# A change to a kernel

A Trainium2 kernel in raw Bass. Each change is traced through the code before it is run; then its result is given, and at the end why.

## The inputs

From the reference program:

~~~python
kernel_name = 'mk_adaln_attn_ffn_d1_seqx_r4_448bc6'
~~~

The reference program's inputs, by name, type and shape:

~~~text
x: float32 [32, 64, 1024]
itok_B_3_7: int32 [32]
itok_B_6_15: int32 [32]
L0_cond_weight: float32 [8, 1024, 1024]
L0_attn_w_qkv: float32 [3072, 1024]
L0_attn_q_ln_w: float32 [1024]
L0_attn_q_ln_b: float32 [1024]
L0_attn_k_ln_w: float32 [1024]
L0_attn_k_ln_b: float32 [1024]
L0_attn_w_out: float32 [1024, 1024]
L0_cond2_base_weight: float32 [1024, 1024]
L0_cond2_base_bias: float32 [1024]
L0_cond2_lora_A_w: float32 [32, 16, 1024]
L0_cond2_lora_B_w: float32 [32, 1024, 16]
L0_ffn_W: float32 [1024, 1024]
L0_ffn_b: float32 [1024]
L0_ffn_A: float32 [64, 1024]
L0_ffn_B: float32 [1024, 64]
L0_ffn_gate_w: float32 [4, 1024]
L0_ffn_gate_b: float32 [4]
~~~

## The kernel

This version passes the check below. Parts that the changes do not touch are left out, as marked.

~~~python
from contextlib import ExitStack
from functools import partial
import numpy as np
import concourse.bass as bass
from concourse import mybir
ALU = mybir.AluOpType
ACT = mybir.ActivationFunctionType
AX_X = mybir.AxisListType.X
F32 = mybir.dt.float32
F32R = mybir.dt.float32r
I32 = mybir.dt.int32
P = 128
# ... lines 13 to 15 left out
QUARTERS = 4
RAW_SLOTS = 6
Q, K, V, O, G, F = range(6)
def adaln_attention_ffn(nc, x, ids_expert, ids_lora, w_cond, w_qkv, q_w, q_b, k_w, k_b, w_out,
                        w_base, b_base, lora_a, lora_b, w_ffn, b_ffn, ffn_a, ffn_b, gate_w, gate_b, out):
    B, S, D = x.shape
    E = w_cond.shape[0]
    KC = D // P
    NT = B * S // P
    PAIRS = NT // 2
    HEADS = 32
    DH = D // HEADS
    QO = D // QUARTERS
    OB = QO // P
    HC = KC // 2
    SQ = 32
    NB = P // SQ
# ... lines 33 to 35 left out
    RANK = lora_a.shape[1]
    N_LORA = lora_a.shape[0]
    MAXR = ffn_a.shape[0]
    NG = gate_w.shape[0]
    AG = MAXR + NG
# ... lines 41 to 51 stand in the diff
    SLOPES = [float(np.float32(1.0) / np.float32(2.0) ** np.float32((h + 1) * 8.0 / HEADS)) for h in range(HEADS)]
    x_rows = x.rearrange("b s d -> (b s) d").rearrange("(t p) d -> t p d", p=P)
    out_rows = out.rearrange("b s d -> (b s) d").rearrange("(t p) d -> t p d", p=P)
    wc_rows = w_cond.rearrange("e (q ob p) (h i) -> q h e ob p i", q=QUARTERS, p=P, h=2)
    wq_rows = w_qkv[0:D, :].rearrange("(o p) (h i) -> o h p i", p=P, h=2)
    x_halves = x.rearrange("b s d -> (b s) d").rearrange("(t p) (h i) -> t h p i", p=P, h=2)
    w_rows = {Q: w_qkv[0:D, :], K: w_qkv[D:2 * D, :], V: w_qkv[2 * D:3 * D, :], O: w_out, G: w_ffn}
# ... lines 59 to 61 left out
    def dram(name, chunked):
        return nc.dram_tensor(name, (NT, P, KC, P) if chunked else (NT, P, D), F32).ap()
# ... lines 64 to 70 left out
    with ExitStack() as ctx:
        def sb(name, shape, dt=F32, scope=ctx):
            return scope.enter_context(nc.sbuf_tensor(name, shape, dt))
        def sem(name):
            return ctx.enter_context(nc.semaphore(name))
        def sem2(name):
            return [sem(f"{name}{u}") for u in range(2)]
        ident = sb("ident", [P, P])
        ids_sb = sb("ids_sb", [1, 2 * B], I32)
        ids_pack = sb("ids_pack", [1, B // PACK], I32)
        ln_cols = sb("ln_cols", [P, 4, KC * NB])
        eps_col = sb("eps_col", [P, 1])
        bn_st = sb("bn_st", [P, 2, 6])
# ... lines 84 to 95 stand in the diff
        c_part = sb("c_part", [P, NT, QO], F32, cond)
        wc_raw = sb("wc_raw", [P, RAW_SLOTS, HC, P], F32, cond)
        c_sum = sb("c_sum", [P, 2, QO], F32, cond)
        cT_sb = sb("cT_sb", [P, 2, OB, P], F32, cond)
        c_low = sb("c_low", [S, 2 * QO], F32, cond)
        cond.close()
        early = ExitStack()
        w0_hi = sb("w0_hi", [P, KC, D], F32R, early)
        w0_lo = sb("w0_lo", [P, KC, D], F32R, early)
        alibi = sb("alibi", [P, HEADS, S], F32, early)
        early.close()
# ... lines 107 to 122 stand in the diff
        act_hi = sb("act_hi", [P, 2, KC, P], F32R)
        act_lo = sb("act_lo", [P, 2, KC, P], F32R)
        nat = sb("nat", [P, 2, D])
        until_o = ExitStack()
        aux = sb("aux", [P, 2, D], F32, until_o)
        tr_sb = sb("tr_sb", [P, 2, KC, P], F32, until_o)
# ... lines 129 to 141 stand in the diff
        bias_col = sb("bias_col", [P, KC + 1], F32, combine)
        bias_add = sb("bias_add", [P, KC + 1], F32, combine)
        bias_part = sb("bias_part", [P, KC], F32, combine)
# ... lines 145 to 151 stand in the diff
        ffn_b_nat = w_raw[:, :].rearrange("p (k n) -> p k n", k=KC)
        fb_hi, fb_lo = wg_hi, wg_lo
        def bank(name):
            return ctx.enter_context(nc.psum_tensor(name, [P, 512], F32))
        acc = [bank("acc0"), bank("acc1")]
        wps = [bank("wps0"), bank("wps1")]
        xps = [bank(f"xps{n}") for n in range(4)]
        acc3 = [acc[0], acc[1], wps[0]]
        ids_packed = sem("ids_packed")
        ids_in, ident_ready, cols_in, cols_scaled, consts_ready = (
            sem(n) for n in ("ids_in", "ident_ready", "cols_in", "cols_scaled", "consts_ready"))
        x_loaded, xT_stored, xT_loaded = ([sem(f"{n}{r}") for r in range(3)] for n in ("x_loaded", "xT_stored", "xT_loaded"))
        x_turned = sem("x_turned")
        x_copied = sem2("x_copied")
        wc_loaded = [sem(f"wc_loaded{r}") for r in range(RAW_SLOTS)]
        wc_turned, wc_hi_ready, wc_lo_ready = (sem(n) for n in ("wc_turned", "wc_hi_ready", "wc_lo_ready"))
# ... lines 168 to 170 left out
        w_loaded = sem("w_loaded")
        w_turned, w_hi_ready, w_lo_ready = (sem2(n) for n in ("w_turned", "w_hi_ready", "w_lo_ready"))
        act_loaded, act_hi_ready, act_lo_ready = (sem2(n) for n in ("act_loaded", "act_hi_ready", "act_lo_ready"))
        acc_done = [sem2(f"acc_done{c}_") for c in range(3)]
        acc_free = [sem(f"acc_free{c}") for c in range(3)]
        stats_step, var_ready, std_ready, ln_scaled = (sem(n) for n in ("stats_step", "var_ready", "std_ready", "ln_scaled"))
        nat_ready, turned, tr_ready, tr_stored = (sem2(n) for n in ("nat_ready", "turned", "tr_ready", "tr_stored"))
        q_loaded, k_loaded, scores_done, scores_biased, max_ready, shifted, exp_ready, sum_ready, rsum_ready, probs_ready, pT_done = (
            sem(n) for n in ("q_loaded", "k_loaded", "scores_done", "scores_biased", "max_ready", "shifted",
                             "exp_ready", "sum_ready", "rsum_ready", "probs_ready", "pT_done"))
        pT_ready, pT_used = sem2("pT_ready"), sem2("pT_used")
        alibi_step, v_spread = sem("alibi_step"), sem("v_spread")
        res_loaded, out_stored = (sem2(n) for n in ("res_loaded", "out_stored"))
        mask_ready, bb_in, wb_loaded, bias_cleared, bias_add_in, bias_step, bias_col_ready, bias_stored, bias_row_in = (
            sem(n) for n in ("mask_ready", "bb_in", "wb_loaded", "bias_cleared", "bias_add_in", "bias_step",
                             "bias_col_ready", "bias_stored", "bias_row_in"))
# ... lines 187 to 193 stand in the diff
        from_one_pe = [*turned, *c_turned, *pT_used]
        from_one_act = [*cT_ready, *tr_ready, *pT_ready]
        from_one_dve = [*acc_free, scores_biased]
        from_one_sp = [*cT_stored, *tr_stored, *out_stored]
# ... lines 198 to 211 left out
        def wc_blocks(i):
# ... lines 213 to 215 left out
            first = NT * (n + 1) + (2 * t if t < 2 else t + 2)
# ... lines 217 to 253 left out
        def over_combine(eng, main, tail):
            for t in range(GT):
                main(t, t // 2, t % 2)
                if t == 0:
                    tail(O, NT - 1, PAIRS - 1, 1)
        def over_last(eng, main, tail):
# ... lines 260 to 265 left out
            with eng.Fori(0, PAIRS - 2) as j:
                pair(j)
            pair(PAIRS - 2)
            main(NT - 1, PAIRS - 1, 1)
            tail(NT - 2, PAIRS - 1, 0)
            tail(NT - 1, PAIRS - 1, 1)
        def uses(p, i):
            return PAIRS * min(p, G) + (GT // 2 if p == F else 0) + i
        def tiles_before(p):
            return NT * min(p, G) + (GT if p == F else 0)
        def acts_in(p, i, u):
            last = GT if p == F else 2 * i + u if p == G else -1
            adapters = sum(t % 2 == u and t <= last for t in ADAPTER_TILES)
# ... lines 279 to 284 stand in the diff
            return 4 * blocks(p, b) + (1 if isinstance(b, int) and b == KC else 4)
        block = ctx.enter_context(nc.Block())
        @block.sync
        def _(sp):
# ... lines 289 to 291 left out
            def load_columns(n):
                with nc.allow_non_contiguous_dma(reason="layer norm weights by square"):
                    for a in range(NB):
                        sp.dma_start(ln_cols[a * SQ:(a + 1) * SQ, n, :],
                                     (q_w, q_b, k_w, k_b)[n].rearrange("(m j) -> j m", j=SQ)).then_inc(cols_in, 16)
            def load_squares(dst, rows, loaded):
                for b, part in enumerate(rows):
                    sp.dma_start(dst[b * SQ:(b + 1) * SQ, :].rearrange("i (k a j) -> i k a j", k=KC, a=NB), part).then_inc(loaded, 16)
# ... lines 300 to 327 left out
            def step(i):
# ... lines 329 to 345 left out
            def load_w(p, b):
                if not (p == K and isinstance(b, int) and b == 0):
                    sp.wait_ge(w_turned[1], blocks(p, b))
                if isinstance(b, int) and b == KC:
                    sp.dma_start(w_raw[0:MAXR, :], ffn_a).then_inc(w_loaded, 16)
                    sp.dma_start(w_raw[MAXR:AG, :], gate_w).then_inc(w_loaded, 16)
                elif p == O:
                    for g in range(4):
                        src = w_out.rearrange("n (c g d) -> n g c d", g=4, d=DH)[bass.ds(b * P, P), g, :, :]
                        sp.dma_start(w_raw[:, g * KC * DH:(g + 1) * KC * DH].rearrange("p (c d) -> p c d", d=DH), src).then_inc(w_loaded, 16)
                else:
                    squares = w_rows[p][bass.ds(b * P, P), :].rearrange("(a i) (k b j) -> b i k a j", i=SQ, k=KC, j=SQ)
# ... lines 358 to 365 stand in the diff
                if p == O:
                    sp.wait_ge(tr_stored[u], 16 * (uses(V, i) + 1) + 1)
                if p == F:
                    sp.wait_ge(tr_stored[u], 16 * (uses(O, i) + 1) + 1)
                if p == G:
                    if t in COLUMN_TILES:
                        sp.dma_start(act_raw[:, u, :, :], base_cols[COLUMN_TILES[t], :, :, :]).then_inc(act_loaded[u], 16)
                        return
                    for n in range(P // RANK):
                        adapter = sp.value_load(ids_sb[0:1, bass.ds(B + P // RANK * ADAPTER_TILES[t] + n, 1)], min_val=0, max_val=N_LORA - 1)
                        sp.dma_start(act_raw[:, u, :, n * RANK:(n + 1) * RANK],
                                     lora_b_rows[bass.ds(adapter, 1), :, :, :].rearrange("a p o r -> p (a o) r")).then_inc(act_loaded[u], 16)
                    return
                if p == F:
                    load_squares(act_raw[:, u, :, :].rearrange("p k n -> p (k n)"), turned_tile(tr_d[O], t), act_loaded[u])
                    return
                sp.dma_start(act_raw[:, u, :, :].rearrange("p k n -> p (k n)"),
                             act_src[p][bass.ds(t, 1), :, :, :].rearrange("a p k n -> p (a k n)")).then_inc(act_loaded[u], 16)
            def turned_tile(src, t):
                squares = src[bass.ds(t, 1), :, :].rearrange("o (a j) (k b i) -> b j (o k) a i", j=SQ, k=KC, i=SQ)
# ... lines 386 to 392 stand in the diff
                    for b in range(NB):
                        sp.dma_start(la_sq[b * SQ + s * RANK:b * SQ + (s + 1) * RANK, :, :], squares[b, :, :, :]).then_inc(la_loaded[s], 16)
            def load_lora_rows(t, i, u):
                if isinstance(t, int) and t < 2:
                    sp.wait_ge(g_stored, 16 * LT)
                    if t == 1:
                        sp.wait_ge(acc_done[2][1], GT // 2)
                else:
                    sp.wait_ge(acc_done[2][u], GT // 2 + i)
                for n in range(4):
                    sp.dma_start(gl_st[n * R2:(n + 1) * R2, 1 - u, :].bitcast(F32),
# ... lines 404 to 447 left out
            def main_combine(t, i, u):
# ... lines 449 to 489 left out
            def tail(p, t, i, u):
                sp.wait_ge(tr_ready[u], uses(p, i) + 2)
                dst = (tr_d[p][bass.ds(t, 1), :, :, :].rearrange("a p k n -> p (a k n)") if p == V
# ... lines 493 to 521 left out
        def _(pe):
            start(pe, from_one_pe)
            pe.wait_ge(ident_ready, 2)
            def turn_x(i):
# ... lines 526 to 530 left out
                for k in range(HC):
                    last = nc.tensor.transpose(xps[2 + u][:, k * P:(k + 1) * P], x_in[:, i % 3, k, :], ident[:, :])
                last.then_inc(x_turned, 1)
            def turn_block(g):
# ... lines 535 to 537 left out
                for k in range(HC):
                    last = nc.tensor.transpose(wc_bank(g)[:, k * P:(k + 1) * P], wc_raw[:, g % RAW_SLOTS, k, :], ident[:, :])
                last.then_inc(wc_turned, 1)
            def turn_c(i):
# ... lines 542 to 545 left out
                for ob in range(OB):
                    last = nc.tensor.transpose(wps[0][:, u * QO + ob * P:u * QO + (ob + 1) * P], c_sum[:, u, ob * P:(ob + 1) * P], ident[:, :])
                last.then_inc(c_turned[u], 1)
            def expert_products(i, s, packed):
# ... lines 550 to 553 left out
                for k in range(HC):
                    for a in range(2):
                        last = nc.tensor.matmul(acc[u][:, s * QO:(s + 1) * QO], x_st[:, i % 3, k, s, :, :].rearrange("p a n -> p (a n)"),
# ... lines 557 to 560 left out
            def step(i):
# ... lines 562 to 578 left out
            for g in range(NT):
# ... lines 580 to 582 left out
                if g == NT // 2:
                    pe.wait_ge(ids_packed, PACK)
                    packs = [pe.value_load(ids_pack[0:1, n:n + 1], min_val=0, max_val=E ** PACK - 1) for n in range(B // PACK)]
            over_steps(step, turn_c)
            pe.wait_ge(wc_lo_ready, NT * (PASSES + 1))
            pe.wait_ge(c_summed, 2 * STEPS)
            def turn_w(p, b):
                rows = AG if isinstance(b, int) and b == KC else P
                extra = 16 if rows == AG else 0
                pe.wait_ge(w_loaded, 16 * loads(p, b) + extra)
                raw = w_raw[0:rows, :]
                for h in range(2):
                    pe.wait_ge(w_lo_ready[h], blocks(p, b))
                    for k in range(4):
# ... lines 597 to 610 stand in the diff
                for h in range(2):
                    pe.wait_ge(w_lo_ready[h], blocks(p + 1, 1 if p == G else 0))
            def turn_ffn_b():
                for w in range(2):
                    pe.wait_ge(fb_loaded[w], 16)
                    pe.wait_ge(tr_ready[w], uses(O, PAIRS) + 1)
                for r in range(2):
# ... lines 618 to 627 stand in the diff
                if isinstance(t, int) and t == 0:
                    for w in range(2):
                        pe.wait_ge(tr_ready[w], uses(V, 0) + 1)
# ... lines 631 to 634 left out
                for half in range(2):
                    if half and not (isinstance(t, int) and t == 0):
                        pe.wait_ge(tr_ready[1 - u], uses(V, i + u) + 1)
                    for c in range(KC):
                        for g in (2 * half, 2 * half + 1):
                            rows = slice(DH * g, DH * g + DH)
                            for s in range(2):
                                last = nc.tensor.matmul(xps[g][s * S:(s + 1) * S, c * S:(c + 1) * S],
# ... lines 643 to 646 left out
            def turn_probs(t, g):
                pe.wait_ge(probs_ready, 4 * t + g + 1)
                pe.wait_ge(pT_ready[g % 2], 2 * t + g // 2 + 1)
                for n in range(4):
                    h = 8 * g + 2 * n
                    last = nc.tensor.transpose(xps[g % 2][:, n * P:(n + 1) * P],
# ... lines 653 to 658 left out
            def products(p, u, c, dst, cols, close, between=nothing):
                done = 0
                for k in range(KC):
                    for n, (a, w) in enumerate(((act_hi, w_hi[p]), (act_hi, w_lo[p]), (act_lo, w_hi[p]))):
                        last = nc.tensor.matmul(dst, a[:, u, k, :], w[:, k, cols], start=(k == 0 and n == 0),
                                                stop=(close and k == KC - 1 and n == 2))
                        done += 1
                        if done % 2 == 0:
                            between(done // 2 - 1)
                return last
            def main(p, t, i, u):
# ... lines 670 to 678 left out
                for c in range(2):
# ... lines 680 to 683 left out
                    between = partial(turn_early, late[0]) if late and c else nothing
                    products(p, u, c, acc[c][:, :], slice(c * 512, (c + 1) * 512), True, between).then_inc(acc_done[c][u], 1)
            def main_combine(t, i, u):
# ... lines 687 to 691 left out
                for c in range(3):
                    pe.wait_ge(acc_free[c], (NT * G if c < 2 else 0) + t + 1)
                    first, end = (max(c * FCH, min((c + 1) * FCH, AG + m * P)) for m in (n, n + 1))
                    plain = t not in COLUMN_TILES or first == end
                    last = products(G, u, c, acc3[c][:, 0:FCH], slice(c * FCH, (c + 1) * FCH), True)
                    if not plain:
                        last = nc.tensor.matmul(acc3[c][:, first - c * FCH:end - c * FCH], ident_r[:, :],
                                                ident_r[:, first - AG - n * P:end - AG - n * P],
                                                start=False, stop=True, skip_group_check=True)
                    last.then_inc(acc_done[c][u], 1)
                    if t == GT - 1 and c == 1:
                        turn_ffn_b()
# ... lines 704 to 734 stand in the diff
            def tail(p, t, i, u):
                if p == V:
                    pe.wait_ge(v_spread, t + 1)
                    pe.wait_ge(tr_ready[1 - u], uses(V, i + u) + 1)
                    def weigh_v(g):
                        pe.wait_ge(pT_ready[g % 2], 2 * t + g // 2 + 2)
                        for s in range(2):
                            for n in range(4):
                                hp = 4 * g + n
                                col = hp // 2 % 4 * P + s * S
                                last = nc.tensor.matmul(xps[2 + hp // 8][S * (hp % 2):S * (hp % 2) + S, col:col + S],
                                                        v_bd[:, s, hp, :], pT_sb[:, g % 2, n, s * S:(s + 1) * S], start=True, stop=True)
                        last.then_inc(pT_used[g % 2] if g < 3 else turned[u], 1)
                    for g in range(4):
                        if g > 0 and g < 3:
                            turn_probs(t, g + 1)
                        weigh_v(g)
# ... lines 752 to 758 stand in the diff
            start(act, from_one_act)
            act.wait_ge(consts_ready, 1)
            def copy_c(i):
# ... lines 762 to 764 left out
                nc.scalar.activation(cT_sb[:, u, :, :].rearrange("p o n -> p (o n)"), wps[0][:, u * QO:(u + 1) * QO], ACT.Copy).then_inc(cT_ready[u], 1)
            def block_hi(g):
# ... lines 767 to 770 left out
                nc.scalar.activation(wc_place(g)[0], wc_bank(g)[:, :].rearrange("p (k n) -> p k n", k=HC), ACT.Copy).then_inc(wc_hi_ready, 1)
# ... lines 772 to 792 left out
            def step(i):
# ... lines 794 to 803 left out
            def split_w(p, b):
                last_block = isinstance(b, int) and b == KC
                n, off = (AG, 0) if last_block else (P, AG if p == G else 0)
# ... lines 807 to 809 left out
                for h in range(2):
                    act.wait_ge(w_turned[h], blocks(p, b) + 1)
                    cols = slice(0, AG) if last_block else bass.ds(off + b * P, P)
# ... lines 813 to 828 left out
            def exponentials(t, groups):
                for g in groups:
                    act.wait_ge(shifted, 4 * t + g + 1)
                    part = scores[:, 8 * g:8 * g + 8, :]
# ... lines 833 to 852 left out
            def main_combine(t, i, u):
                if t + 1 < GT:
                    split_act(G, t + 1, i + u, 1 - u)
                else:
                    split_act(F, 0, 0, 0)
                for c in range(3):
                    act.wait_ge(acc_done[c][u], (uses(G, 0) if c < 2 else 0) + i + 1)
                    part = slice(c * FCH, (c + 1) * FCH)
                    if t in ADAPTER_TILES and c == 0:
                        if ADAPTER_TILES[t] == 0:
                            for w in range(2):
# ... lines 864 to 871 stand in the diff
                    nc.scalar.activation(fb_hi[:, 0, r * 512:(r + 1) * 512], xps[2 + r][:, :], ACT.Copy).then_inc(fb_hi_ready, 1)
# ... lines 873 to 878 stand in the diff
                act.wait_ge(acc_free[2], GT + t + 1)
                nc.scalar.activation(aT_st[:, :], wps[1][:, 0:P], ACT.Copy).then_inc(aT_ready, 1)
            def prep(p, b):
                split_w(p + 1, b)
            def tail(p, t, i, u):
                if p != V:
# ... lines 885 to 888 left out
                act.wait_ge(tr_stored[1 - u], 16 * uses(p, i + u) + 1)
                for h in range(2):
                    last = nc.scalar.activation(tr_sb[:, 1, 4 * h:4 * h + 4, :].rearrange("p k n -> p (k n)"), xps[2 + h][:, :], ACT.Copy)
                last.then_inc(tr_ready[u], 1)
            def mid(p, t, i, u):
# ... lines 894 to 902 left out
                for s in range(2):
                    pairs = v_bd[:, s, :, :].rearrange("p (g m) d -> p g m d", g=4)
                    for two in range(2):
                        last = nc.scalar.activation(pairs[two * S:(two + 1) * S, :, :, two * DH:(two + 1) * DH],
# ... lines 907 to 921 left out
        def _(dve):
# ... lines 923 to 929 left out
            def block_lo(g):
                dve.wait_ge(wc_hi_ready, g + 1)
                hi, lo = wc_place(g)
# ... lines 933 to 947 left out
            def add_halves(i, s):
                q, h, t, u = place(i)
                dve.wait_ge(c_low_ready, i + 1)
                if h:
                    dve.wait_ge(c_turned[u], c_tiles(i) + 1)
                    dst = c_sum[s * S:(s + 1) * S, u, :]
                else:
                    if q:
                        dve.wait_ge(c_ready[u], c_tiles(i) - PAIRS + 1)
                    dst = c_part[s * S:(s + 1) * S, t, :]
# ... lines 958 to 961 left out
            def step(i):
# ... lines 963 to 982 left out
            def split_w(p, b):
                last_block = isinstance(b, int) and b == KC
                n, off = (AG, 0) if last_block else (P, AG if p == G else 0)
                for h in range(2):
                    dve.wait_ge(w_hi_ready[h], blocks(p, b) + 1)
                    cols = slice(0, AG) if last_block else bass.ds(off + b * P, P)
# ... lines 989 to 991 left out
            def clip_v(t, i, u, c):
# ... lines 993 to 996 left out
                dve.wait_ge(acc_done[c][u], uses(V, i) + 1)
                nc.vector.tensor_scalar(v_nat[:, c * 512:(c + 1) * 512], acc[c][:, :], CLIP, -CLIP, ALU.min, ALU.max).then_inc(acc_free[c], 1)
            def bias_max(t, g):
                n, part = 4 * t + g, scores[:, 8 * g:8 * g + 8, :]
                dve.wait_ge(scores_done, n + 1)
                nc.vector.tensor_tensor(part, xps[g][:, :].rearrange("p (h k) -> p h k", k=S), alibi[:, 8 * g:8 * g + 8, :], ALU.add).then_inc(scores_biased, 1)
                dve.wait_ge(scores_biased, n + 2)
                nc.vector.tensor_reduce(smax[:, 8 * g:8 * g + 8], part, AX_X, ALU.max).then_inc(max_ready, 1)
            def normalize(t, g):
                n, part = 4 * t + g, scores[:, 8 * g:8 * g + 8, :]
                dve.wait_ge(exp_ready, n + 1)
                nc.vector.tensor_reduce(ssum[:, 8 * g:8 * g + 8], part, AX_X, ALU.add).then_inc(sum_ready, 1)
                dve.wait_ge(sum_ready, n + 1)
                nc.vector.reciprocal(smax[:, 8 * g:8 * g + 8], ssum[:, 8 * g:8 * g + 8]).then_inc(rsum_ready, 1)
                dve.wait_ge(rsum_ready, n + 1)
                nc.vector.tensor_tensor(part, part, smax[:, 8 * g:8 * g + 8].unsqueeze(2).to_broadcast([P, 8, S]), ALU.mult).then_inc(probs_ready, 1)
            def softmax(t, clip):
# ... lines 1014 to 1019 stand in the diff
                normalize(t, 0)
                bias_max(t, 2)
# ... lines 1022 to 1027 left out
            def turn_out(p, i, u):
                dve.wait_ge(tr_stored[u], 16 * uses(p, i) + 1)
                nc.vector.transpose(tr_sb[:, u, :, :].rearrange("p k n -> p (k n)"), nat[:, u, :]).then_inc(turned[u], 1)
                if p == O:
                    dve.wait_ge(turned[u], uses(p, i) + 2)
                    dve.sem_inc(tr_ready[u], 1)
# ... lines 1034 to 1038 left out
            def main(p, t, i, u):
# ... lines 1040 to 1083 left out
                if p == O:
# ... lines 1085 to 1088 left out
                    for c in range(2):
                        dve.wait_ge(acc_done[c][u], uses(p, i) + 1)
                        part = (slice(None), u, slice(c * 512, (c + 1) * 512))
# ... lines 1092 to 1094 left out
                    for c in range(2):
                        dve.wait_ge(acc_free[c], NT * O + t + 2)
                    turn_out(p, i, u)
            def base_bias(b):
                n = AG if b == KC else P
                dve.wait_ge(wb_loaded, 16 * (b + 1) + (16 if b == KC else 0))
                nc.vector.tensor_tensor(nat[0:n, 0, :], w_raw[0:n, :], bb_row[0:n, :], ALU.mult).then_inc(bias_step, 1)
                dve.wait_ge(bias_step, 3 * b + 1)
                nc.vector.tensor_reduce(bias_part[0:n, :], nat[0:n, 0, :].rearrange("p (k n) -> p k n", k=KC), AX_X, ALU.add).then_inc(bias_step, 1)
                dve.wait_ge(bias_step, 3 * b + 2)
                nc.vector.tensor_reduce(bias_col[0:n, b:b + 1], bias_part[0:n, :], AX_X, ALU.add).then_inc(bias_step, 1)
            def main_combine(t, i, u):
                if t == 0:
                    nc.vector.memset(bias_col[:, :], 0.0).then_inc(bias_cleared, 1)
                    nc.vector.memset(bias_add[:, :], 0.0).then_inc(bias_cleared, 1)
# ... lines 1110 to 1117 stand in the diff
                    dve.wait_ge(bias_cleared, 2)
                    for w in range(2):
# ... lines 1120 to 1171 stand in the diff
                nc.vector.tensor_scalar(gate[:, 1, :], ag[:, MAXR:AG], gate[:, 0, 0:1], None, ALU.subtract).then_inc(gate_step, 1)
                dve.wait_ge(gate_exp, t + 1)
                nc.vector.tensor_scalar(gate[:, 3, :], gate[:, 2, :], 1.0, None, ALU.is_lt).then_inc(gate_step, 1)
                dve.wait_ge(gate_step, n + 3)
                nc.vector.tensor_tensor(gate[:, 4, 0:1], gate[:, 3, 0:1], gate[:, 3, 1:2], ALU.mult).then_inc(gate_step, 1)
                dve.wait_ge(gate_step, n + 4)
                nc.vector.tensor_tensor(gate[:, 5, 0:1], gate[:, 4, 0:1], gate[:, 3, 2:3], ALU.mult).then_inc(gate_step, 1)
                dve.wait_ge(gate_step, n + 5)
                nc.vector.tensor_copy(a_msk[:, 0:8], ag[:, 0:8])
                nc.vector.tensor_scalar(a_msk[:, 8:16], ag[:, 8:16], gate[:, 3, 0:1], None, ALU.mult)
                nc.vector.tensor_scalar(a_msk[:, 16:32], ag[:, 16:32], gate[:, 4, 0:1], None, ALU.mult)
                nc.vector.tensor_scalar(a_msk[:, 32:64], ag[:, 32:64], gate[:, 5, 0:1], None, ALU.mult).then_inc(gate_step, 1)
                dve.wait_ge(gate_step, n + 6)
                dve.wait_ge(aT_done, t)
                nc.vector.tensor_copy(a_parts[:, 0, :].bitcast(F32R), a_msk[:, :]).then_inc(a_ready, 1)
                dve.wait_ge(a_ready, 2 * t + 1)
                nc.vector.tensor_tensor(a_parts[:, 1, :].bitcast(F32R), a_msk[:, :], a_parts[:, 0, :], ALU.subtract).then_inc(a_ready, 1)
            def prep(p, b):
                if p == O and not (isinstance(b, int) and b == KC):
# ... lines 1191 to 1198 stand in the diff
        def _(pool):
            nc.gpsimd.memset(ident[:, :], 0.0).then_inc(ident_ready, 1)
            nc.gpsimd.memset(eps_col[:, :], LN_EPS).then_inc(consts_ready, 1)
# ... lines 1202 to 1214 stand in the diff
                    return
                pool.wait_ge(c_summed, 2 * i + 2)
                nc.gpsimd.tensor_tensor(c_sum[:, u, :], c_sum[:, u, :], c_part[:, t, :], ALU.add).then_inc(c_ready[u], 1)
            over_steps(add_parts, nothing)
            def split_act(p, i, u):
                pool.wait_ge(act_hi_ready[u], uses(p, i) + 1)
                nc.gpsimd.tensor_tensor(act_lo[:, u, :, :], act_raw[:, u, :, :], act_hi[:, u, :, :].bitcast(F32), ALU.subtract).then_inc(act_lo_ready[u], 1)
            def build_alibi(part):
                if part == 0:
# ... lines 1224 to 1233 left out
                else:
# ... lines 1235 to 1237 left out
                    nc.gpsimd.affine_select(out=rows, in_=rows, compare_op=ALU.is_ge, fill=MASKED, base=0,
                                            pattern=[[0, HEADS], [-1, S]], channel_multiplier=1).then_inc(alibi_step, 1)
                    pool.wait_ge(alibi_step, HEADS + 4 + s)
            def shift(t):
                for g in range(4):
                    part = scores[:, 8 * g:8 * g + 8, :]
                    pool.wait_ge(max_ready, 4 * t + g + 1)
                    nc.gpsimd.tensor_tensor(part, part, smax[:, 8 * g:8 * g + 8].unsqueeze(2).to_broadcast([P, 8, S]), ALU.subtract).then_inc(shifted, 1)
# ... lines 1246 to 1258 left out
                    build_alibi({0: 3, NT - 3: 4}[t])
            def main_combine(t, i, u):
                if t + 1 < GT:
# ... lines 1262 to 1267 stand in the diff
            pool.wait_ge(xs_lo_ready, STEPS)
            over_phases(pool, nothing, main, nothing, nothing, nothing)
            over_combine(pool, main_combine, nothing)
            over_last(pool, main_last, nothing)
# ... lines 1272 to 1290 left out
~~~

## The check

Each version is built for the chip and then run in the instruction-level simulator with its race detector on. The run must end, and the outputs must be finite and agree with the reference within bounds. A version can fail by a data race, a semaphore race, a deadlock, NaN or inf, wrong values, a read of memory that it has not written, or a refusal by the build. The simulator fills memory that was never written with NaN and refuses most reads of bytes that still belong to an earlier tile.

## Change 1, to the kernel above

~~~diff
--- before.py
+++ after.py
@@ -41,11 +41,12 @@
     R2 = 2 * RANK
     FCH = (D + AG) // 3
     FW = D + AG
+    FX = R2 + FW
     LT = B * RANK // P
     GT = KC + LT
     ADAPTER_TILES = {2 + 2 * a: a for a in range(LT)}
     COLUMN_TILES = {t: n for n, t in enumerate(t for t in range(GT) if t not in ADAPTER_TILES)}
-    assert S * 2 == P and FCH * 3 == D + AG and 4 * R2 == P and 2 * MAXR == P and NG == 4
+    assert R2 <= KC * P // 32 and HEADS <= KC * P // 32 and S * 2 == P and FCH * 3 == D + AG and 4 * R2 == P and 2 * MAXR == P and NG == 4
     assert OB == 2 and E * OB == NT and KC == 2 * HC
     assert D % 512 == 0 and NT % 2 == 0 and HEADS * S == 2048
     SCALE = float(DH) ** -0.5
@@ -84,12 +85,11 @@
         mean_var = sb("mean_var", [P, 2])
         std_rstd = sb("std_rstd", [P, 2])
         wait_pad = sb("wait_pad", [P, 1])
-        seq_mask = sb("seq_mask", [R2, P])
         w_raw = sb("w_raw", [P, D])
         cond = ExitStack()
         wc = [sb(f"wc{h}", [P, E, HC, 2, QO], F32R, cond) for h in range(2)]
         x_st = sb("x_st", [P, 3, HC, 2, 2, S], F32R, cond)
-        over_w = sb("over_w", [P, 2 * KC * (D + FW) + HEADS * S - 4 * E * HC * QO - 3 * HC * 2 * P], F32, cond)
+        over_w = sb("over_w", [P, 2 * KC * (D + FX) + HEADS * S - 4 * E * HC * QO - 3 * HC * 2 * P], F32, cond)
         x_in = sb("x_in", [P, 3, HC, P], F32, cond)
         over_act = sb("over_act", [P, 5 * D - 3 * HC * P], F32, cond)
         x_tr = sb("x_tr", [P, 3, HC, P], F32, cond)
@@ -107,16 +107,15 @@
         wg_hi = sb("wg_hi", [P, KC, FW], F32R)
         wg_lo = sb("wg_lo", [P, KC, FW], F32R)
         la_T = sb("la_T", [P, KC, R2])
-        u_seq = sb("u_seq", [R2, P])
         u_st = sb("u_st", [P, P], F32R)
         ag = sb("ag", [P, AG])
         a_msk = sb("a_msk", [P, MAXR])
         a_parts = sb("a_parts", [P, 2, MAXR])
         aT_st = sb("aT_st", [P, P], F32R)
         gate = sb("gate", [P, 8, NG])
-        over_alibi = sb("over_alibi", [P, 2 * KC * D + HEADS * S - (2 * KC * FW + KC * R2 + 3 * P + AG + 3 * MAXR + 8 * NG)])
-        w1_hi = sb("w1_hi", [P, KC, FW], F32R)
-        w1_lo = sb("w1_lo", [P, KC, FW], F32R)
+        over_alibi = sb("over_alibi", [P, 2 * KC * D + HEADS * S - (2 * KC * FW + KC * R2 + 2 * P + AG + 3 * MAXR + 8 * NG)])
+        w1_hi = sb("w1_hi", [P, KC, FX], F32R)
+        w1_lo = sb("w1_lo", [P, KC, FX], F32R)
         w_hi = {Q: w0_hi, K: w1_hi, V: w0_hi, O: w1_hi, G: wg_hi, F: w1_hi}
         w_lo = {Q: w0_lo, K: w1_lo, V: w0_lo, O: w1_lo, G: wg_lo, F: w1_lo}
         act_raw = sb("act_raw", [P, 2, KC, P])
@@ -129,13 +128,13 @@
         until_o.close()
         g_out = sb("g_out", [P, 2, FW], F32R)
         bias_row = sb("bias_row", [P, FW])
-        over_tr = sb("over_tr", [P, 4 * D - 3 * FW])
+        u_nat = sb("u_nat", [P, R2])
+        u_parts = sb("u_parts", [P, 4, R2])
+        la_sq = sb("la_sq", [P, KC, SQ])
+        over_tr = sb("over_tr", [P, 4 * D - 3 * FW - 5 * R2 - KC * SQ])
         attn = ExitStack()
         v_bd = sb("v_bd", [P, 2, HEADS // 2, 2 * DH], F32, attn)
         pT_sb = sb("pT_sb", [P, 2, 4, P], F32, attn)
-        rel = sb("rel", [P, S], F32, attn)
-        smax = sb("smax", [P, HEADS], F32, attn)
-        ssum = sb("ssum", [P, HEADS], F32, attn)
         attn.close()
         combine = ExitStack()
         ident_r = sb("ident_r", [P, P], F32R, combine)
@@ -145,7 +144,8 @@
         bb_row = sb("bb_row", [P, D], F32, combine)
         combine.close()
         gl_st = sb("gl_st", [P, 2, FW], F32R)
-        la_sq = sb("la_sq", [P, KC, SQ])
+        smax, ssum, u_mask = (ln_cols[:, n, :] for n in range(3))
+        rel = pT_sb[:, 0, 0, 0:S]
         q_in, k_in = (aux[:, n, :].rearrange("p (k n) -> p k n", k=KC) for n in range(2))
         v_nat = tr_sb[:, 0, :, :].rearrange("p k n -> p (k n)")
         scores = nat[:, :, :].rearrange("p a n -> p (a n)").rearrange("p (h k) -> p h k", k=S)
@@ -187,7 +187,9 @@
         la_loaded, gl_loaded, fb_loaded = sem2("la_loaded"), sem2("gl_loaded"), sem2("fb_loaded")
         ident_r_ready, comb_hi, g_stored = (sem(n) for n in ("ident_r_ready", "comb_hi", "g_stored"))
         la_ready = sem("la_ready")
-        u_done, u_masked, u_step, u_ready = (sem(n) for n in ("u_done", "u_masked", "u_step", "u_ready"))
+        u_done, u_masked, u_step, u_split, uT_done, u_ready = (
+            sem(n) for n in ("u_done", "u_masked", "u_step", "u_split", "uT_done", "u_ready"))
+        la_hi_ready, la_lo_ready = sem("la_hi_ready"), sem("la_lo_ready")
         fb_turned, fb_hi_ready, fb_lo_ready = (sem(n) for n in ("fb_turned", "fb_hi_ready", "fb_lo_ready"))
         ag_done, ag_ready, gate_step, gate_exp, a_ready, aT_done, aT_ready = (
             sem(n) for n in ("ag_done", "ag_ready", "gate_step", "gate_exp", "a_ready", "aT_done", "aT_ready"))
@@ -279,6 +281,11 @@
             return 16 * (uses(p, i) + 1 + (P // RANK - 1) * adapters + ((NB - 1) * (i + 1) if p == F else 0))
         def blocks(p, b):
             return KC * (p - 1) + b
+        def last_cols(c):
+            return slice(0, R2 + FCH) if c == 0 else slice(R2 + c * FCH, R2 + (c + 1) * FCH)
+        def last_part(c, first=0, end=FCH):
+            off = R2 if c == 0 else 0
+            return acc3[c][:, off + first:off + end]
         def nothing(*_):
             pass
         def loads(p, b):
@@ -358,8 +365,6 @@
                     load_squares(w_raw[:, :], [squares[n, :, :, :, :] for n in range(NB)], w_loaded)
             def load_act(p, t, i, u):
                 sp.wait_ge(act_lo_ready[u], uses(p, i))
-                if p == F and not (isinstance(t, int) and t < 2):
-                    sp.wait_ge(u_done, t - 1)
                 if p == Q and isinstance(t, int) and t < 2:
                     sp.wait_ge(x_turned, 2 * NT)
                     sp.wait_ge(cT_stored[u], 16 * (PAIRS * (QUARTERS - 1) + 1) + 1)
@@ -386,7 +391,10 @@
                 return [squares[n, :, :, :, :] for n in range(NB)]
             def load_lora_a(t):
                 adapters = [sp.value_load(ids_sb[0:1, bass.ds(B + 2 * t + s, 1)], min_val=0, max_val=N_LORA - 1) for s in range(2)]
-                if not (isinstance(t, int) and t == 0):
+                if isinstance(t, int) and t == 0:
+                    for w in range(2):
+                        sp.wait_ge(tr_stored[w], 16 * uses(O, PAIRS) + 1)
+                else:
                     sp.wait_ge(la_ready, t)
                 for s, n in enumerate(adapters):
                     squares = lora_a[bass.ds(n, 1), :, :].rearrange("a r (k b j) -> b (a r) k j", b=NB, j=SQ)
@@ -597,14 +605,14 @@
                         last = nc.tensor.transpose(wps[h][:, k * P:k * P + rows],
                                                    raw[:, (4 * h + k) * P:(4 * h + k + 1) * P], ident[0:rows, 0:rows])
                     last.then_inc(w_turned[h], 1)
-            def lora_u(t, u):
-                pe.wait_ge(la_ready, t + 1)
-                if not (isinstance(t, int) and t == 0):
-                    pe.wait_ge(u_masked, t)
-                for k in range(KC):
-                    last = nc.tensor.matmul(xps[1][0:R2, 0:P], la_T[:, k, :], act_raw[:, u, k, :],
-                                            start=(k == 0), stop=(k == KC - 1))
-                last.then_inc(u_done, 1)
+            def turn_u(t, step):
+                if step == 6:
+                    pe.wait_ge(u_split, t + 1)
+                    nc.tensor.transpose(wps[1][:, P:2 * P], u_parts[:, :, :].rearrange("p a r -> p (a r)"), ident[:, :]).then_inc(uT_done, 1)
+            def turn_gated(t, step):
+                if step == 10:
+                    pe.wait_ge(a_ready, 2 * t + 2)
+                    nc.tensor.transpose(wps[1][:, 0:P], a_parts[:, :, :].rearrange("p a r -> p (a r)"), ident[:, :]).then_inc(aT_done, 1)
             def before(p):
                 if p == Q:
                     return
@@ -618,10 +626,6 @@
                     for o in range(4):
                         last = nc.tensor.transpose(xps[2 + r][:, o * P:(o + 1) * P], ffn_b_nat[:, 4 * r + o, :], ident[:, :])
                 last.then_inc(fb_turned, 1)
-            def before_last():
-                pe.wait_ge(act_loaded[0], acts_in(F, 0, 0))
-                pe.wait_ge(tr_ready[0], uses(O, PAIRS) + 1)
-                lora_u(0, 0)
             def scores_all(t, i, u):
                 pe.wait_ge(q_loaded, 16 * NB * (t + 1))
                 pe.wait_ge(k_loaded, 16 * NB * (t + 1))
@@ -704,31 +708,32 @@
             def main_last(t, i, u):
                 pe.wait_ge(act_hi_ready[u], uses(F, i) + 1)
                 pe.wait_ge(act_lo_ready[u], uses(F, i) + 1)
+                pe.wait_ge(la_lo_ready, t + 1)
+                def add_rows(c):
+                    return nc.tensor.matmul(last_part(c), u_st[:, :], gl_st[:, 1 - u, c * FCH:(c + 1) * FCH],
+                                            start=False, stop=True, skip_group_check=True)
                 for c in range(3):
                     pe.wait_ge(acc_free[c], (tiles_before(F) if c < 2 else GT) + t + 1)
-                    products(F, u, c, acc3[c][:, 0:FCH], slice(c * FCH, (c + 1) * FCH), True)
+                    cols = last_cols(c)
+                    between = partial((nothing, turn_u, turn_gated)[c], t)
+                    last = products(F, u, c, acc3[c][:, 0:cols.stop - cols.start], cols, True, between)
                     if c == 0:
+                        last.then_inc(u_done, 1)
+                    if c == 1:
                         pe.wait_ge(u_ready, t + 1)
                         pe.wait_ge(gl_loaded[u], 64 * (i + 1))
-                    last = nc.tensor.matmul(acc3[c][:, 0:FCH], u_st[:, :], gl_st[:, 1 - u, c * FCH:(c + 1) * FCH],
-                                            start=False, stop=True, skip_group_check=True)
-                    if c == 0:
-                        last.then_inc(ag_done, 1)
-                    if c == 1:
-                        pe.wait_ge(a_ready, 2 * t + 2)
-                        nc.tensor.transpose(wps[1][:, 0:P], a_parts[:, :, :].rearrange("p a r -> p (a r)"), ident[:, :]).then_inc(aT_done, 1)
+                        add_rows(0).then_inc(ag_done, 1)
+                    if c:
+                        add_rows(c)
                 pe.wait_ge(aT_ready, t + 1)
                 if isinstance(t, int) and t == 0:
                     pe.wait_ge(fb_lo_ready, 2)
                 for c in range(3):
                     first = AG if c == 0 else 0
                     for n, w in enumerate((fb_hi, fb_lo)):
-                        last = nc.tensor.matmul(acc3[c][:, first:FCH], aT_st[:, :], w[:, 0, c * FCH + first - AG:(c + 1) * FCH - AG],
+                        last = nc.tensor.matmul(last_part(c, first), aT_st[:, :], w[:, 0, c * FCH + first - AG:(c + 1) * FCH - AG],
                                                 start=False, stop=(n == 1), skip_group_check=True)
                     last.then_inc(acc_done[c][u], 1)
-                if not (isinstance(t, int) and t == NT - 1):
-                    pe.wait_ge(act_loaded[1 - u], acts_in(F, i + u, 1 - u))
-                    lora_u(t + 1, 1 - u)
             def prep(p, b):
                 if p == V or isinstance(b, int) and b == KC:
                     turn_w(p + 1, b)
@@ -752,7 +757,6 @@
             over_phases(pe, before, main, prep, tail, nothing)
             before(G)
             over_combine(pe, main_combine, tail)
-            before_last()
             over_last(pe, main_last, nothing)
         @block.scalar
         def _(act):
@@ -864,8 +868,20 @@
                                 act.wait_ge(tr_stored[w], 16 * uses(O, PAIRS) + 1)
                         else:
                             act.wait_ge(g_stored, 16 * ADAPTER_TILES[t])
-                    dst = w_hi[F][:, COLUMN_TILES[t], part] if t in COLUMN_TILES else g_out[:, 0, part]
+                    dst = w_hi[F][:, COLUMN_TILES[t], R2 + c * FCH:R2 + (c + 1) * FCH] if t in COLUMN_TILES else g_out[:, 0, part]
                     nc.scalar.activation(dst, acc3[c][:, 0:FCH], ACT.Copy).then_inc(comb_hi, 1)
+                if t == GT - 2:
+                    split_a(0)
+            def split_a(t):
+                act.wait_ge(la_ready, t + 1)
+                if not (isinstance(t, int) and t == 0):
+                    act.wait_ge(u_done, t)
+                nc.scalar.activation(w_hi[F][:, :, 0:R2], la_T[:, :, :], ACT.Copy).then_inc(la_hi_ready, 1)
+            def copy_u(t, i, u):
+                act.wait_ge(uT_done, t + 1)
+                if not (isinstance(t, int) and t == 0):
+                    act.wait_ge(acc_done[2][1 - u], GT // 2 + i + u)
+                nc.scalar.activation(u_st[:, :], wps[1][:, P:2 * P], ACT.Copy).then_inc(u_ready, 1)
             def before_last():
                 act.wait_ge(fb_turned, 1)
                 for r in range(2):
@@ -873,6 +889,9 @@
             def main_last(t, i, u):
                 if not (isinstance(t, int) and t == NT - 1):
                     split_act(F, t + 1, i + u, 1 - u)
+                copy_u(t, i, u)
+                if not (isinstance(t, int) and t == NT - 1):
+                    split_a(t + 1)
                 act.wait_ge(gate_step, 6 * t + 2)
                 nc.scalar.activation(gate[:, 2, :], gate[:, 1, :], ACT.Exp).then_inc(gate_exp, 1)
                 act.wait_ge(aT_done, t + 1)
@@ -1014,6 +1033,7 @@
                 if isinstance(t, int) and t == 0:
                     dve.wait_ge(alibi_step, HEADS + 5)
                     for w in range(2):
+                        dve.wait_ge(tr_ready[w], uses(V, 0) + 1)
                         dve.wait_ge(turned[w], uses(V, 0) + 1)
                 bias_max(t, 0)
                 bias_max(t, 1)
@@ -1110,8 +1130,9 @@
                 for c in range(3):
                     dve.wait_ge(comb_hi, 3 * t + c + 1)
                     part = slice(c * FCH, (c + 1) * FCH)
-                    hi = w_hi[F][:, COLUMN_TILES[t], part] if t in COLUMN_TILES else g_out[:, 0, part]
-                    lo = w_lo[F][:, COLUMN_TILES[t], part] if t in COLUMN_TILES else g_out[:, 1, part]
+                    wide = slice(R2 + c * FCH, R2 + (c + 1) * FCH)
+                    hi = w_hi[F][:, COLUMN_TILES[t], wide] if t in COLUMN_TILES else g_out[:, 0, part]
+                    lo = w_lo[F][:, COLUMN_TILES[t], wide] if t in COLUMN_TILES else g_out[:, 1, part]
                     nc.vector.tensor_tensor(lo, acc3[c][:, 0:FCH], hi.bitcast(F32), ALU.subtract).then_inc(acc_free[c], 1)
                 if t == 0:
                     dve.wait_ge(bb_in, 16)
@@ -1120,52 +1141,55 @@
                         dve.wait_ge(turned[w], uses(O, PAIRS) + 1)
                 if t <= KC:
                     base_bias(t)
+                if t == GT - 2:
+                    turn_a(0)
+                    split_a(0)
                 if t == KC:
                     dve.wait_ge(bias_add_in, 32)
                     dve.wait_ge(bias_step, 3 * KC + 3)
                     nc.vector.tensor_tensor(bias_col[:, 0:KC], bias_col[:, 0:KC], bias_add[:, 0:KC], ALU.add).then_inc(bias_col_ready, 1)
                     nc.vector.tensor_tensor(bias_col[0:AG, KC:KC + 1], bias_col[0:AG, KC:KC + 1], bias_add[0:AG, KC:KC + 1], ALU.add).then_inc(bias_col_ready, 1)
             def before_last():
-                turn_a(0)
                 for r in range(2):
                     dve.wait_ge(fb_hi_ready, 2)
                     nc.vector.tensor_tensor(fb_lo[:, 0, r * 512:(r + 1) * 512], xps[2 + r][:, :],
                                             fb_hi[:, 0, r * 512:(r + 1) * 512].bitcast(F32), ALU.subtract).then_inc(fb_lo_ready, 1)
                 dve.wait_ge(bias_row_in, 16)
-                split_u(0, 0, 0)
             def turn_a(t):
                 for w in range(2):
                     dve.wait_ge(la_loaded[w], 16 * NB * (t + 1))
                 if not (isinstance(t, int) and t == 0):
-                    dve.wait_ge(u_done, t)
+                    dve.wait_ge(la_lo_ready, t)
                 nc.vector.transpose(la_T[:, :, :].rearrange("p k r -> p (k r)"), la_sq[:, :, :].rearrange("p k j -> p (k j)")).then_inc(la_ready, 1)
-            def split_u(t, i, u):
+            def split_a(t):
+                dve.wait_ge(la_hi_ready, t + 1)
+                nc.vector.tensor_tensor(w_lo[F][:, :, 0:R2], la_T[:, :, :], w_hi[F][:, :, 0:R2].bitcast(F32), ALU.subtract).then_inc(la_lo_ready, 1)
+            def split_u(t):
                 dve.wait_ge(u_done, t + 1)
-                nc.vector.tensor_tensor(u_seq[:, :], xps[1][0:R2, 0:P], seq_mask[:, :], ALU.mult).then_inc(u_masked, 1)
+                nc.vector.tensor_tensor(u_nat[:, :], acc[0][:, 0:R2], u_mask[:, :], ALU.mult).then_inc(u_masked, 1)
                 dve.wait_ge(u_masked, t + 1)
-                if not (isinstance(t, int) and t == 0):
-                    dve.wait_ge(acc_done[2][1 - u], GT // 2 + i + u)
-                nc.vector.tensor_copy(u_st[0:R2, :], u_seq[:, :]).then_inc(u_step, 1)
-                nc.vector.tensor_copy(u_st[R2:2 * R2, :], u_seq[:, :]).then_inc(u_step, 1)
-                dve.wait_ge(u_step, 3 * t + 2)
-                nc.vector.tensor_tensor(u_st[2 * R2:3 * R2, :], u_seq[:, :], u_st[0:R2, :].bitcast(F32), ALU.subtract).then_inc(u_step, 1)
-                nc.vector.tensor_tensor(u_st[3 * R2:4 * R2, :], u_seq[:, :], u_st[0:R2, :].bitcast(F32), ALU.subtract).then_inc(u_ready, 1)
+                dve.wait_ge(uT_done, t)
+                twice = u_nat[:, :].unsqueeze(1).to_broadcast([P, 2, R2])
+                nc.vector.tensor_copy(u_parts[:, 0:2, :].bitcast(F32R), twice).then_inc(u_step, 1)
+                dve.wait_ge(u_step, t + 1)
+                nc.vector.tensor_tensor(u_parts[:, 2:4, :].bitcast(F32R), twice, u_parts[:, 0:2, :], ALU.subtract).then_inc(u_split, 1)
             def main_last(t, i, u):
+                split_u(t)
+                if not (isinstance(t, int) and t == NT - 1):
+                    turn_a(t + 1)
                 gates(t)
                 if not (isinstance(t, int) and t == NT - 1):
-                    turn_a(t + 1)
+                    split_a(t + 1)
                 dve.wait_ge(out_stored[u], 16 * i + 1)
                 for c in range(3):
                     dve.wait_ge(acc_done[c][u], (uses(F, 0) if c < 2 else GT // 2) + i + 1)
                     first = AG if c == 0 else 0
-                    nc.vector.tensor_tensor(nat[:, u, c * FCH + first - AG:(c + 1) * FCH - AG], acc3[c][:, first:FCH],
+                    nc.vector.tensor_tensor(nat[:, u, c * FCH + first - AG:(c + 1) * FCH - AG], last_part(c, first),
                                             bias_row[:, c * FCH + first:(c + 1) * FCH], ALU.add).then_inc(acc_free[c], 1)
-                if not (isinstance(t, int) and t == NT - 1):
-                    split_u(t + 1, i + u, 1 - u)
             def gates(t):
                 n = 6 * t
                 dve.wait_ge(ag_done, t + 1)
-                nc.vector.tensor_tensor(ag[:, :], acc[0][:, 0:AG], bias_row[:, 0:AG], ALU.add).then_inc(ag_ready, 1)
+                nc.vector.tensor_tensor(ag[:, :], last_part(0, 0, AG), bias_row[:, 0:AG], ALU.add).then_inc(ag_ready, 1)
                 dve.wait_ge(ag_ready, t + 1)
                 nc.vector.tensor_reduce(gate[:, 0, 0:1], ag[:, MAXR:AG], AX_X, ALU.max).then_inc(gate_step, 1)
                 dve.wait_ge(gate_step, n + 1)
@@ -1191,8 +1215,8 @@
                     turn_w(p + 1, b)
                 split_w(p + 1, b)
             over_phases(dve, nothing, main, prep, nothing, nothing)
+            over_combine(dve, main_combine, nothing)
             dve.wait_ge(mask_ready, 3)
-            over_combine(dve, main_combine, nothing)
             before_last()
             over_last(dve, main_last, nothing)
         @block.gpsimd
@@ -1202,13 +1226,6 @@
             pool.wait_ge(ident_ready, 1)
             nc.gpsimd.affine_select(out=ident[:, :], in_=ident[:, :], compare_op=ALU.not_equal, fill=1.0, base=0,
                                     pattern=[[-1, P]], channel_multiplier=1).then_inc(ident_ready, 1)
-            nc.gpsimd.memset(seq_mask[:, :], 1.0).then_inc(mask_ready, 1)
-            pool.wait_ge(mask_ready, 1)
-            nc.gpsimd.affine_select(out=seq_mask[:, :].rearrange("r (s n) -> r s n", s=2), in_=seq_mask[:, :].rearrange("r (s n) -> r s n", s=2),
-                                    compare_op=ALU.is_ge, fill=0.0, base=0, pattern=[[-RANK, 2], [0, S]], channel_multiplier=1).then_inc(mask_ready, 1)
-            pool.wait_ge(mask_ready, 2)
-            nc.gpsimd.affine_select(out=seq_mask[:, :].rearrange("r (s n) -> r s n", s=2), in_=seq_mask[:, :].rearrange("r (s n) -> r s n", s=2),
-                                    compare_op=ALU.is_ge, fill=0.0, base=RANK - 1, pattern=[[RANK, 2], [0, S]], channel_multiplier=-1).then_inc(mask_ready, 1)
             def add_parts(i):
                 q, h, t, u = place(i)
                 if not h:
@@ -1262,6 +1279,14 @@
                     split_act(G, i + u, 1 - u)
                 else:
                     split_act(F, 0, 0)
+                if t == 0:
+                    for w in range(2):
+                        pool.wait_ge(tr_ready[w], uses(V, 0) + 1)
+                    nc.gpsimd.memset(u_mask, 0.0).then_inc(mask_ready, 1)
+                    pool.wait_ge(mask_ready, 1)
+                    for n in range(2):
+                        nc.gpsimd.memset(u_mask[n * S:(n + 1) * S, n * RANK:(n + 1) * RANK], 1.0).then_inc(mask_ready, 1)
+                    pool.wait_ge(mask_ready, 3)
             def main_last(t, i, u):
                 if not (isinstance(t, int) and t == NT - 1):
                     split_act(F, i + u, 1 - u)
~~~

### Trace

1. Hunks in order.
 - FX = R2 + FW and a wider assert.
 - seq_mask goes, and over_w is sized with FX.
 - u_seq goes, over_alibi gains P floats, and w1_hi/w1_lo become [P, KC, FX].
 - u_nat, u_parts and la_sq are placed in the old tr_sb area. smax, ssum and u_mask become views of ln_cols, and rel a view of pT_sb.
 - New semaphores: u_split, uT_done, la_hi_ready, la_lo_ready.
 - New helpers: last_cols, last_part.
 - SP: load_act drops its u_done wait, and load_lora_a(0) waits tr_stored.
 - PE: lora_u and before_last go, turn_u and turn_gated are added, and main_last is rebuilt around acc[0] with 32 extra columns.
 - ACT: split_a and copy_u. DVE: a tr_ready wait in softmax, shifted destination columns, turn_a/split_a/split_u, gates reordered.
 - Pool: seq_mask is replaced by u_mask, built at combine t = 0. The DVE mask_ready wait moves.

2. Sizes. OB = 2 gives QO = 256, D = 1024, KC = 8. The asserts give R2 = 32, RANK = 16, S = 64, MAXR = 64, NG = 4, so AG = 68, FW = 1092, FCH = 364, FX = 1124. `acc3[c][:, 0:cols.stop - cols.start]` is 396 wide for c = 0 and 364 otherwise. A bank holds 512 fp32 values, so it fits. last_cols(2) ends at 32 + 1092 = 1124, inside FX.

3. Does SBUF still fit? In floats, the base is ident 128, ids_sb 2B, ids_pack, ln_cols 128, eps 1, bn 12, three small ones, w_raw 1024. With B = 32 and each rounded to 32 bytes it is about 1408. The w0/alibi region is 18432, w1 is 2·8·1124 = 17984, act_raw/hi/lo/nat is 8192, aux/tr_sb is 4096, and attn is 2048 + 1024 = 3072. That makes 53184 floats = 212736 bytes. Rounding ag, over_alibi, bias_row and over_tr adds 64: 212800. The Trainium skill's SBUF page puts about 208 KiB in reach, so very little remains. The growth is +2048 for w1, -512 for seq_mask, -512 for rel/smax/ssum, so 1024. over_tr = 4096 - 3276 - 160 - 256 = 404, positive. The sum fits, narrowly; the size of ids_pack is not printed as a number.

4. Do the cond overlays still line up? over_w grows by 2·KC·R2, exactly w1's growth. With NT = 16 and E = 8, over_w is 36416 - 32768 - 3072 = 576 floats. Cond ends at 5D + 1536 + 4096 + 3072 + 512 + 512 + 512 = 15360 past act_raw, the end of pT_sb.
 rel now starts at 14336, which is cT_sb's start for that NT; before, it began at 15360. Can Pool write rel while a cT_sb store is in flight? The Q loads from tile 2 on follow all cT stores on SP, and the loads of tiles 0 and 1 wait on cT_stored. The place of build_alibi(0) is left out (lines 1246 to 1258), so this stays open. The later side closes: probabilities, hence pT_sb writes, follow `dve.wait_ge(alibi_step, HEADS + 5)`.

5. smax and ssum over ln_cols. Are the layer norm weights still being read? `dve.wait_ge(tr_ready[w], uses(V, 0) + 1)` asks for 2·PAIRS + 1 on both slots, from a base of 1: the layer norm of every Q and K tile done. Does it add a cycle? scores_all on PE already waits that value before scores_done, so no.

6. u_mask. Pool waits tr_ready, zeroes 32 columns, waits mask_ready 1, then writes ones at partitions 0:64, columns 0:16 and partitions 64:128, columns 16:32. That is token row against adapter rank, matching la_sq rows `s * RANK`. DVE waits 3 after combine. Pool reaches it at t = 0 with no dependence on that wait.

7. la_sq on tr_sb. It spans 3440 to 3696, in tr_sb slot 1. `sp.wait_ge(tr_stored[w], 16 * uses(O, PAIRS) + 1)` covers all O stores. The call must follow SP's own tail(O, NT-1); its position is in left-out lines. u_nat and u_parts follow transitively: DVE split_u needs u_done, which needs la_lo_ready, which needs this load.

8. split_a(0) at t = GT-2. DVE needs la_loaded, ACT needs la_ready. Before that ACT has split G tile GT-1, and DVE has freed acc3 for tile GT-2, so PE can finish tile GT-1 and `acc_done[2][1]` ≥ GT/2 can arrive. The printed SP waits thus form no cycle. The destination w1[:, :, 0:32] was last read by O products, finished before the G acc_done that ACT waited for. la_T lies at 17472, in the old alibi, dead after the last softmax.

9. Rewrites of that prefix. ACT split_a(t) waits `u_done, t`, put on the last c = 0 product of tile t-1, after both hi and lo were read. DVE's lo follows la_hi_ready. turn_a(t) waits `la_lo_ready, t`, which stands after ACT's hi read and DVE's lo read of la_T. SP's next load waits la_ready t. Closed.

10. main_last t = 0 on PE. c = 0 products raise u_done to 1. c = 1 runs 24 products; between gets steps 0 to 11, so step 6 transposes u_parts into wps[1] cols P:2P after u_split 1. DVE reads acc[0] during this while PE writes acc[1] and wps[1]: no shared bank. PE waits u_ready 1 before add_rows(0), so DVE's acc[0] read is over. gates reads acc[0] while PE writes acc[1] and wps[0]. turn_gated at step 10 of c = 2 writes wps[1] after u_ready, so ACT's read of that bank has ended. The next uT write follows aT_ready. Does a transpose clear bits of an open group? Its zero region is wps[1] alone.

11. Do the rows agree? u_parts is hi, hi, lo, lo in 32-column groups, transposed to 128 rows: the same order as the old u_st, against the same gl_st rows. The masked F32R copy and subtract follow the form of a_parts. Transposes are fp32 with ident.

12. u_st reuse, t = 1 (i = 0, u = 1): `acc_done[2][0]` ≥ GT/2 + 1, F tile 0. t = 2: `acc_done[2][1]` ≥ GT/2 + 1, tile 1. t = NT-1 = 15 (i = 7, u = 1): acc_done[2][0] ≥ GT/2 + 8, tile 14. Correct. u_parts waits uT_done t; u_step counts 1 per tile, waited as t + 1.

13. Cycle check for a middle tile. DVE: split_u(t), turn_a(t+1), gates(t), split_a(t+1). ACT: split_act, copy_u(t), split_a(t+1), then exp. ACT's split_a needs turn_a(t+1), now ahead of gates, and u_done t+1, already given. DVE's split_a needs ACT's hi, which does not need gates. So a_ready from gates(t) feeds PE freely. The one question is whether SP loads adapter t+1 before anything that needs tile t finished. Its printed waits are la_ready t+1 and, for gl rows, the tile two back; the call order is left out. The final tile skips turn_a and split_a.

14. Removed u_done wait in load_act: in F, act_raw has only the ACT and Pool split readers now, and act_lo_ready[u] at uses(F, i) covers them. PE's act_loaded waits went with lora_u. `last_part(c, first)` shifts only c = 0 by 32, with widths 296 and 364, as nat and bias_row expect. acc_free[0] for the next tile comes after the last DVE read.

15. Weighing. The printed lines order every new access. Left open are rel over cT_sb, the SP call order around load_lora_a, and a total only narrowly under the limit. The riskiest new access is DVE's read of acc[0][:, 0:R2] between PE's writes of that bank; `pe.wait_ge(u_ready, t + 1)` closes it. The forecast is a pass, with a race on rel or a hang at load_lora_a the likeliest miss.

Verdict before the run: it passes the check (chance of passing: 70 in 100).

### Result

The version passed the check. It also gave the right result on a Trainium2 chip.

## Why change 1 passed

A near version failed with a data race:

~~~text
RaceCondition: Serialization hazard (Pool instruction with Q7 core 0 writing SBUF partitions 64-79 then Pool instruction with Q7 core 4 writing SBUF partitions 64-79): the earlier instruction is Pool instruction #241 and engine Pool is only synchronized with Pool instructions through #239 when the current instruction issues; two Q7 cores both reading, or both writing, the same 16 SBUF partitions at the same time can corrupt data and hang the Pool engine (seen on trn2 hardware). Make the Pool engine wait for the earlier instruction's completion before it issues the current one.
Earlier instruction:
[cut]
~~~

From that version to this one:

~~~diff
--- before.py
+++ after.py
@@ -1287,4 +1287,5 @@
                     for n in range(2):
                         nc.gpsimd.memset(u_mask[n * S:(n + 1) * S, n * RANK:(n + 1) * RANK], 1.0).then_inc(mask_ready, 1)
+                    pool.wait_ge(mask_ready, 3)
             def main_last(t, i, u):
                 if not (isinstance(t, int) and t == NT - 1):
~~~

The place that could most easily have broken is the Pool queue after the new u_mask writes. At combine t = 0 Pool zeroes u_mask, waits `pool.wait_ge(mask_ready, 1)`, then writes ones at partitions 0:64 and 64:128. In the second of these the Q7 cores count from start partition 64, so core 0 writes 64-79. Pool's next compute instruction is the `split_act` of t = 1, whose `act_lo[:, u, :, :]` starts at partition 0, so there core 4 writes 64-79. Its wait on `act_hi_ready` orders it behind ACT, not behind Pool's own memset. DVE's wait on mask_ready holds only DVE.

`pool.wait_ge(mask_ready, 3)` closes this: one increment from the zeroing memset and one from each half make 3. The near version lacks only that line. Its message names core 0 then core 4 on partitions 64-79 and Pool synchronized only through #239. Likely #239 is the zeroing memset and #241 the second half; the second instruction's text is cut.

The two half writes touch different partitions, so they need no wait between them. The deciding rule, two Q7 cores on the same 16 partitions without a completion wait, comes from the message. The GPSIMD page adds that consecutive Pool instructions are no barrier between cores.

The trace in hindsight. The forecast was right. Step 6 came nearest the decisive place: it followed the three memsets and "DVE waits 3 after combine", but never named Pool's own wait for 3 or asked which core serves partition 64, so the risk was left unclosed. Step 15 ranked DVE's read of acc[0] as riskiest; that access is ordered. Steps 4, 7 and 13 rested on left-out lines: the place of build_alibi(0), the SP position of load_lora_a(0) and its later call order. The pass settles these for the checker, as well as the fit in SBUF that step 3 left narrow. The run on the chip gave the right result.

To carry over. When a change adds Pool writes starting at a partition other than 0, map the Q7 cores from that start and find Pool's own completion wait before its next instruction that covers the same partitions from another start.
